# A change to a kernel

A Trainium2 kernel in raw Bass. Each change is traced through the code before it is run; then its result is given, and at the end why.

## The inputs

From the reference program:

~~~python
kernel_name = 'mk_xattn_ffn_d2_seqx_r4_5a370c'
~~~

The reference program's inputs, by name, type and shape:

~~~text
x: float32 [32, 128, 256]
ctx_1024: float32 [32, 128, 256]
mask_BxS_bk1: bool [32, 128]
L0_ffn_w12: float32 [8, 1024, 256]
L0_ffn_w3: float32 [8, 256, 512]
L0_ffn_gate_w: float32 [8, 256]
L1_ffn_w1: float32 [1024, 256]
L1_ffn_b1: float32 [1024]
L1_ffn_w2: float32 [256, 1024]
L1_ffn_b2: float32 [256]
~~~

## The kernel

This version passes the check below. Parts that the changes do not touch are left out, as marked.

~~~python
from contextlib import ExitStack
import concourse.bass as bass
from concourse import mybir
ALU = mybir.AluOpType
ACT = mybir.ActivationFunctionType
DT = mybir.dt
F32, F32R, F16, BF16 = DT.float32, DT.float32r, DT.float16, DT.bfloat16
I32, U32, U8 = DT.int32, DT.uint32, DT.uint8
AX_X = mybir.AxisListType.X
P = 128
T = 32
D = 256
DC = D // P
E = 8
H = 512
HC = H // P
F = 1024
FC = F // P
Q = 4
NQ = T // Q
R = 2 * Q
# ... lines 22 to 29 left out
TOKENS = PAD + 2 * T * P
# ... lines 31 to 33 left out
READ = 8
LN_EPS = 1e-5
RMS_EPS = 1e-6
QUANT_EPS = 1e-5
# ... lines 38 to 45 left out
HUGE = 3e38
def after(eng, sem, count):
    if not (isinstance(count, int) and count <= 0):
        eng.wait_ge(sem, count)
# ... lines 50 to 57 left out
        self.eng, self.sem, self.start, self.n = eng, sem, start, 0
# ... lines 59 to 101 left out
NORM_N = MOMENTS_N + 1 + RSQRT_N
def at_tile(step, i, k, behind):
    shift, kk = divmod(k - behind, R)
    ii = i + shift
    if not isinstance(ii, int) or 0 <= ii < NR:
        step(ii, kk)
def build(nc, x, turned, c_rows, c_turned, mask, w12, w3, gate, w1, b1, w2, b2, out):
    z_rows = nc.dram_tensor("z_rows", (Z_ROWS, ZW // 2), I32, kind="Internal").ap()
    token_rows = nc.dram_tensor("rows_of_tokens", (TOKENS, D), F32, kind="Internal").ap()
    b1_rows = nc.dram_tensor("b1_part_rows", (2, F), F32, kind="Internal").ap()
    whole = ExitStack()
    with whole:
        def sbw(name, shape, dt):
            return whole.enter_context(nc.sbuf_tensor(name, shape, dt))
        def sem(name):
            return whole.enter_context(nc.semaphore(name))
        PS = whole.enter_context(nc.psum_tensor("banks", [P, 8, 512], F32))
        X1 = sbw("x_rows", [P, T, D], F32)
# ... lines 120 to 125 stand in the diff
            return moe.enter_context(nc.sbuf_tensor(name, shape, dt))
        W12 = sbm("w12_parts", [P, E, 2, DC, 2 * H], F16)
        W3H = sbm("w3_high", [P, E, HC, D], F32R)
        W3L = sbm("w3_low", [P, E, HC, D], F32R)
# ... lines 130 to 141 stand in the diff
            def _(sp):
                first_layer[0](sp)
                second_layer[0](sp)
            @block.gpsimd
            def _(pool):
                first_layer[1](pool)
                second_layer[1](pool)
            @block.scalar
            def _(act):
                first_layer[2](act)
                second_layer[2](act)
            @block.tensor
            def _(pe):
                first_layer[3](pe)
                second_layer[3](pe)
            @block.vector
            def _(dve):
                first_layer[4](dve)
                second_layer[4](dve)
def raw_w12(W12, w12_raw, e):
    if e == E - 1:
        return w12_raw[:, :]
# ... lines 164 to 166 left out
def layer0(nc, sem, sbm, PS, X1, ident, ident16, rowmask, W12, W3H, W3L, w12_raw, wsc, blk_exp, blk_row,
           blk_inv, z_rows, token_rows, xd, turned, gate, mask, w12, w3):
    first = sbm("first", [P, T, E], F16)
    second = sbm("second", [P, T, E], F16)
    pos = sbm("places", [P, T, 2], F32)
    dl = sbm("gaps", [P, T], F32)
    told_in = sbm("told_in", [P, NB, 4], F32)
    blk_code = sbm("blk_code", [P, NB], F32)
    spill = sbm("spill_rows", [P, NB], F32)
    hit, aim, share = (sbm(n, [P, READ], F32) for n in ("hits", "aims", "shares"))
    weight = sbm("row_weights", [P, NB], F32)
    dest = sbm("row_tokens", [P, NB], U32)
    shift = sbm("shift", [P, E + 1], F32)
    nil = sbm("zero_rows", [P, ZW // 2], F32)
    st = ExitStack()
    with st:
        def sb(name, shape, dt=F32):
            return st.enter_context(nc.sbuf_tensor(name, shape, dt))
# ... lines 185 to 189 left out
        ones = sb("ones", [P, P])
# ... lines 191 to 197 left out
        gT = sb("gate_T", [P, DC, E])
# ... lines 199 to 229 left out
        rows_in = [sem(f"x_in{g}") for g in range(NQ)]
        zeroed = sem("second_rows_zeroed")
        c_in = [sem("c_in0"), sem("c_in1")]
# ... lines 233 to 236 left out
        x_stat, y_made, norms_made = sem("x_stat"), sem("y_made"), sem("norms_made")
# ... lines 238 to 260 left out
        for b, (x0, x1, z0, z1) in enumerate(batches):
# ... lines 262 to 268 left out
        x_stat_step.update({t - 14: (t, t + 1) for t in range(20, T)})
        z_step = {t: t + 7 if t < 4 else t + 9 for t in range(T - 9)}
        z_step.update({T - 9 + n: T + n // 2 for n in range(4)})
        z_step.update({T - 5 + n: T + 2 + (n + 1) // 2 for n in range(5)})
# ... lines 273 to 276 left out
        for t0, t1 in ROUTES:
            cuts = [t0] + [t for t in range(t0 + 1, t1) if t % ZP == 0] + [t1]
            pieces.append(list(zip(cuts[:-1], cuts[1:])))
        pieces_done = [sum(len(p) for p in pieces[:r + 1]) for r in range(len(ROUTES))]
        route_of = {t: r for r, (t0, t1) in enumerate(ROUTES) for t in range(t0, t1)}
        STEPS = T + 6
        SQUARE0 = 14
        def x_row(t):
            return X1[:, t, :]
        def raw12(e):
            return raw_w12(W12, w12_raw, e)
        def part12(e, part):
            return part_w12(W12, e, part)
        if True:
            def sync0(sp):
                def load_x(g):
                    sp.dma_start(X1[:, Q * g:Q * g + Q, :], xd[:, Q * g:Q * g + Q, :]).then_inc(rows_in[g], 16)
                def load_c(h):
                    after(sp, sc_made, 2 * h - 2)
                    after(sp, xg_made, h - 1)
                    u = h % 2
                    sp.dma_start(cT[:, 2 * u:2 * u + 2, :], turned[:, 2 * h:2 * h + 2, :]).then_inc(c_in[u], 16)
# ... lines 299 to 305 left out
                load_c(0)
                load_c(1)
                for g in range(1, 4):
                    load_x(g)
                for s in range(T):
                    if s % 2 == 0 and s // 2 + 2 < T // 2:
                        load_c(s // 2 + 2)
# ... lines 313 to 320 left out
                _, tail = nc.values_load_multi_w_load_instructions(
                    tail_row[0:1, :], engines=(mybir.EngineType.SP,), min_val=0, max_val=SPARE - P,
                    skip_runtime_bounds_check_because="a region's first row and its count of rows, at most the number of rows")
# ... lines 324 to 328 left out
            def pool0(pool):
                pool.memset(ones[:, :], 1.0).then_inc(ones_made, 1)
                pool.memset(ident[:, :], 0.0).then_inc(ones_made, 1)
                pool.wait_ge(ones_made, 2)
                pool.affine_select(out=tri[:, :], in_=ones[:, :], compare_op=ALU.is_ge, fill=0.0,
                                   base=0, pattern=[[1, P]], channel_multiplier=-1).then_inc(made, 1)
                pool.affine_select(out=ident[:, :], in_=ident[:, :], compare_op=ALU.not_equal, fill=1.0,
                                   base=0, pattern=[[-1, P]], channel_multiplier=1).then_inc(made, 1)
                pool.wait_ge(made, 2)
                pool.tensor_copy(ident16[:, :], ident[:, :]).then_inc(made, 1)
                pool.tensor_copy(ones16[:, :], ones[:, :]).then_inc(made, 1)
                pool.affine_select(out=lower16[:, :], in_=ones[:, :], compare_op=ALU.is_gt, fill=0.0,
# ... lines 341 to 374 left out
            def act0(act):
                a = nc.scalar
                def square(n):
                    e, half = divmod(n, 2)
                    act.wait_ge(w12_in[e], 16)
                    cols = slice(half * 2 * H, (half + 1) * 2 * H)
# ... lines 381 to 391 left out
                def make_y(t):
                    after(act, qp_made, t - (Q - 1))
                    act.wait_ge(norms_made, NORM * (batch_x[t] + 1))
# ... lines 395 to 397 left out
                def make_z(t):
                    after(act, zl_made, t - 1)
                    act.wait_ge(norms_made, NORM * (batch_z[t] + 1))
# ... lines 401 to 423 left out
            def pe0(pe):
                def scores(t):
                    after(pe, sm_made, t - 1)
                    pe.wait_ge(c_in[t // 2 % 2], 16 * (t // 4) + 16)
                    bank = PS[:, t % 2, 0:P]
                    for c in range(DC):
                        chunk = cT[:, t % Q, c * P:(c + 1) * P]
                        pe.matmul(bank, chunk, chunk, start=(c == 0), stop=False)
                    pe.matmul(bank, ident16[:, :], ident16[:, :], start=False, stop=True).then_inc(sc_made, 1)
                def gate_x(t):
                    n = t // 2
                    after(pe, xg_kept, n - 1)
                    pe.wait_ge(c_in[n % 2], 16 * (n // 2) + 16)
                    for u in range(2):
                        for c in range(DC):
                            mm = pe.matmul(PS[:, 4 + n % 2, u * E:(u + 1) * E],
                                           cT[:, (t + u) % Q, (DC + c) * P:(DC + c + 1) * P], gT[:, c, :],
                                           start=(c == 0), stop=(c == DC - 1))
                    mm.then_inc(xg_made, 1)
# ... lines 443 to 450 left out
                def rank(r):
# ... lines 452 to 458 left out
                    for t in range(t0, t1):
                        mm = pe.matmul(bank[:, (t + 1 - t0) * E:], ones16[:, :],
                                       both[:, t:t + 1, :].broadcast_to([P, t1 - t, E]),
                                       start=False, stop=(t == t1 - 1), skip_group_check=True)
                    mm.then_inc(ranked, 1)
                pe.wait_ge(made, 14)
                pe.wait_ge(g_in, 16)
                for c in range(DC):
                    mm = pe.matmul(PS[:, 7, 0:E], ones[:, :], gT[:, c, :], start=(c == 0), stop=(c == DC - 1))
                mm.then_inc(g_summed, 1)
                pe.wait_ge(set_up, SET_UP)
                for s in range(STEPS):
# ... lines 471 to 476 left out
                    if s == T + 2:
                        pe.wait_ge(sm_made, T)
                        pe.wait_ge(squared, 2 * E)
                        pe.matmul(PS[:, 0, 0:2 * E], ones[:, :], ss[:, :], start=True, stop=True).then_inc(totalled, 1)
                    if s - 2 in route_end:
                        rank(route_end.index(s - 2))
            def dve0(dve):
# ... lines 484 to 499 left out
                def gate_y(t):
                    after(dve, qp_made, t - 2)
                    dve.wait_ge(xg_kept, t // 2 + 1)
                    dve.wait_ge(norms_made, NORM * (batch_x[t + 1] + 1))
# ... lines 504 to 508 left out
                def scale_gaps(r):
# ... lines 510 to 513 left out
                    dve.wait_ge(norms_made, NORM * (b + 1))
# ... lines 515 to 518 left out
                def norms(b):
# ... lines 520 to 525 left out
                    ch = Chain(dve, norms_made, NORM * b)
# ... lines 527 to 573 left out
                def scale():
                    ch = Chain(dve, scaled, 0)
                    dve.wait_ge(totalled, 1)
                    sums = PS[:, 0, 0:2 * E].rearrange("p (e two) -> p e two", two=2)
                    ch.link(v.tensor_reduce(tot[:, :], sums, AX_X, ALU.add))
# ... lines 579 to 591 left out
                def low_w(e):
                    dve.wait_ge(w_high, e + 1)
                    after(dve, w_low, 3 * e - 1 if e else 0)
                    for half in range(2):
                        cols = slice(half * 2 * H, (half + 1) * 2 * H)
# ... lines 597 to 601 left out
                def choose(r):
# ... lines 603 to 628 left out
                    ch.post(v.scalar_tensor_tensor(out=a2[:, 0:n, :], in0=first[:, tt, :], scalar=-HUGE,
# ... lines 630 to 636 left out
                def put_down(r):
# ... lines 638 to 647 left out
                    for k, hot_k in enumerate((first, second)):
# ... lines 649 to 666 left out
                def block_tables():
# ... lines 668 to 675 left out
                    ch.link(v.tensor_tensor_scan(bend, ones[:, 0:E], nblk, 0.0, ALU.mult, ALU.add))
# ... lines 677 to 697 left out
                for b, (x0, x1, z0, z1) in enumerate(batches):
# ... lines 699 to 704 left out
                v.scalar_tensor_tensor(out=gT[:, :, :], in0=gT[:, :, :], scalar=1.0 / Z_SCALE,
                                       in1=gmean[:, :].unsqueeze(1).broadcast_to([P, DC, E]), op0=ALU.mult,
                                       op1=ALU.subtract).then_inc(set_up, 1)
                dve.wait_ge(m_in, 16)
                v.tensor_scalar(rowmask[:, :], mf[:, :], -NEG_BIG, NEG_BIG, ALU.mult, ALU.add).then_inc(set_up, 1)
# ... lines 710 to 719 left out
                for s in range(STEPS):
# ... lines 721 to 732 left out
                    for t in range(*x_stat_step.get(s, (0, 0))):
# ... lines 734 to 741 left out
                    for t in z_tiles.get(s - 1, ()):
# ... lines 743 to 758 left out
    with st:
        def sb(name, shape, dt=F32):
            return st.enter_context(nc.sbuf_tensor(name, shape, dt))
        win = sb("w12_of_block", [P, 2, 2, DC, 2 * H], F16)
        zturn = sb("z_turned", [P, ZB, 2 * DC, P], F16)
        s = sb("silu_T", [P, H])
        g = sb("hidden_T", [P, H])
        gh = sb("hidden_T_high", [P, 2, H], F32R)
        gl = sb("hidden_T_low", [P, 2, H], F32R)
# ... lines 768 to 777 left out
        def block_values(eng, table, j, most):
            _, found = nc.values_load_multi_w_load_instructions(
                table[0:1, j:min(j + READ, NB)], engines=(eng,), min_val=0, max_val=most,
                skip_runtime_bounds_check_because="sums of counts that are at most the number of rows or experts")
            return found
        if True:
            def sync1(sp):
# ... lines 785 to 790 left out
                by_token = token_rows[PAD:, :].rearrange("(n t p) d -> p n t d", n=2, p=P)
                def lay_out(g):
                    sp.dma_start(by_token[:, 0, Q * g:Q * g + Q, :], X1[:, Q * g:Q * g + Q, :]).then_inc(rows_in[g], 16)
# ... lines 794 to 809 left out
            def pool1(pool):
                def prepare(e):
                    ch = Chain(pool, w_steps, 20 * (e - PRE))
                    raw = raw_w12(W12, w12_raw, e)
                    high, low = (part_w12(W12, e, part) for part in range(2))
                    for n in range(4):
                        cols = slice(n * H, (n + 1) * H)
                        ch.link(pool.tensor_tensor(raw[:, cols], raw[:, cols], wsc[:, e:e + 1].broadcast_to([P, H]), ALU.mult))
# ... lines 818 to 825 left out
                def hand_out(j):
# ... lines 827 to 829 left out
                    pool.indirect_dma_start(token_rows[:, :], bass.IndirectOffsetOnAxis(ap=dest[:, j:j + 1], axis=0),
                                            X1[:, j % T, :], None, compute_op=ALU.add).then_inc(moved_out[j % ZP], 16)
# ... lines 832 to 841 left out
            def pe1(pe):
# ... lines 843 to 848 left out
                def up(j, u):
                    for half, made in ((0, h1_made), (1, h2_made)):
                        for hc in range(HC):
                            at = half * H + hc * P
                            n = 0
                            for c in range(DC):
                                for zp, wp in ((0, 0), (1, 0), (0, 1)):
                                    k = zp * DC + c
                                    mm = pe.matmul(PS[:, 1 + half + 2 * u, hc * P:(hc + 1) * P],
                                                   win[:, u, wp, c, at:at + P], zturn[:, j % ZB, k, :],
                                                   start=(n == 0), stop=(n == 3 * DC - 1))
                                    n += 1
                        mm.then_inc(made, 1)
                def down(j, u, e):
# ... lines 863 to 865 left out
                    for c in range(HC):
                        for gg, w in ((gh, W3L), (gh, W3H), (gl, W3H)):
                            mm = pe.matmul(PS[:, 6 + u, 0:D], gg[:, u, c * P:(c + 1) * P],
# ... lines 869 to 873 left out
                    mm.then_inc(yo_made, 1)
# ... lines 875 to 893 left out
            def act1(act):
# ... lines 895 to 904 left out
                def keep_y(j, u):
# ... lines 906 to 911 left out
                    a.activation(X1[:, j % T, :], PS[:, 6 + u, 0:D], ACT.Copy, scale=weight[:, j:j + 1]).then_inc(ye_made, 1)
# ... lines 913 to 973 left out
                    if j + 1 < NB:
                        rest_g(j + 1, 1 - u)
                    if (j + 2) % READ == 0 and j + 2 < NB:
                        weigh((j + 2) // READ)
        def sync(sp):
            sync0(sp)
            sync1(sp)
        def gpsimd(pool):
            pool0(pool)
            pool1(pool)
        def scalar(act):
            act0(act)
            act1(act)
        def tensor(pe):
            pe0(pe)
            pe1(pe)
        def vector(dve):
            dve0(dve)
# ... lines 992 to 998 stand in the diff
            return st.enter_context(nc.sbuf_tensor(name, shape, dt))
        w1q = sb("w1_ternary", [P, DC, F], F16)
        w2q = sb("w2_ternary", [P, FC, D], F16)
        wmean = sb("w_means", [P, 2])
        wmore = sb("w_means_by_step", [P, 2])
        magic = sb("magic", [P, 3])
        b3 = sb("b1_parts", [P, F], F32R)
        b2b = sb("b2_rows", [P, D])
        st3 = sb("x3_moments", [P, T, 6])
        low_sel = sb("mid_shares", [P, 2], F16)
        one16 = sb("ones16_ffn", [P, P], F16)
# ... lines 1010 to 1016 stand in the diff
        sums = sb("abs_sums", [P, 2])
        rec = sb("w_scales", [P, 2])
        rows = sb("expert_rows_in", [P, RB, D])
        qT = sb("q_T", [P, 2, D])
        qs = sb("q_neg", [P, R, D])
        ne = sb("neg_scores", [P, Q, P])
        least = sb("neg_max", [P, Q])
        pr = sb("exps", [P, Q, P])
        pT = sb("exps_T", [P, 2, P])
        total = sb("exp_sums", [P, Q])
# ... lines 1027 to 1032 stand in the diff
        c_in = [sem(f"c1_in{k}") for k in range(R)]
        r_in = [sem(f"rows_in{k}") for k in range(R)]
        w_in = [sem("w1_in"), sem("w2_in")]
        w_summed, w_total, scales_made, magic_made, w_round, w_sign = (sem("w_" + n) for n in (
            "summed", "totalled", "scales", "magic", "rounded", "ternary"))
        x2_own, x2_stat, norms_made, q_made = (sem("a1_" + n) for n in ("x2", "x2_stat", "norms", "q"))
        qt_made, qt_kept, sc_made, ne_made, p_made = (sem("a1_" + n) for n in (
            "q_turned", "q_turned_kept", "scores", "neg_scores", "exps"))
# ... lines 1041 to 1050 stand in the diff
        t1 = sb("x_rounded", [P, Q, D])
        x1T = sb("x_steps_T", [P, 2, DC * P], F16)
        h = sb("hidden_ffn", [P, R, F])
        junk = sb("squares", [P, F], BF16)
        t2 = sb("h_rounded", [P, Q, F])
        hT = sb("h_steps_T", [P, 2, FC * P], F16)
        fin = sb("rows_out", [P, Q, D])
        fmean, fvar, frst, ftmp = (sb("ffn_" + n, [P, T]) for n in ("mean", "var", "rst", "tmp"))
        am, al, be, am2, k1, k2, ss = (sb("ffn_" + n, [P, R]) for n in (
            "amax", "alpha", "beta", "amax2", "k1", "k2", "squares"))
        a1, ar, ial, a2, r2, v2, tm2, ah = (sb("ffn_" + n, [P, Q]) for n in (
            "clip", "scaled", "alpha_inv", "clip2", "rst2", "var2", "tmp2", "scaled2"))
        ial3 = sb("ffn_alpha_inv_parts", [P, Q, 3], F32R)
        ialT = sb("ffn_alpha_inv_T", [P, 2, Q * P], F32R)
        w_mid, w2_mid = sem("w_mid_sums"), sem("w2_mid_parts")
        fnorms, d_made, xb_made, am_made, t1_made, links1 = (sem("f_" + n) for n in (
            "norms", "centred", "x_b2", "amax", "x_rounded", "links1"))
        xt_made, xt_kept, h_made, gelu_made, sq_made, am2_made = (sem("f_" + n) for n in (
            "xt_made", "xt_kept", "h_psum", "gelu", "squares", "amax2"))
        links2, t2_made, ht_made, ht_kept, y_made, fin_made = (sem("f_" + n) for n in (
            "links2", "h_rounded", "ht_made", "ht_kept", "y_psum", "final"))
        o_out = [sem(f"out_stored{k}") for k in range(Q)]
        bt_made, bt_kept = sem("f_alpha_turned"), sem("f_alpha_kept")
# ... lines 1074 to 1080 stand in the diff
            return bass.ds(R * i + k, 1)
        def x_row(i, k):
# ... lines 1083 to 1088 stand in the diff
                    sp.dma_start(X1[:, Q * g:Q * g + Q, :], by_token[:, 0, Q * g:Q * g + Q, :]).then_inc(x_in[g], 16)
                def load_rows(t):
                    after(sp, x2_own, sums_done[t - R] if t >= R else 0)
                    sp.dma_start(rows[:, t % RB, :], by_token[:, 1, t, :]).then_inc(r_in[t % R], 16)
# ... lines 1093 to 1099 stand in the diff
                sp.dma_start(b1c[:, :], b1.rearrange("(p c) -> p c", c=F // P)).then_inc(b1_moved, 16)
                load_x(0)
                for t in range(Q):
                    load_rows(t)
                load(0)
                load_x(1)
                for t in range(Q, R):
                    load_rows(t)
                    load(t - Q + 1)
                load_x(2)
                for t in range(R, R + Q):
                    load_rows(t)
                load(Q + 1)
                load(Q + 2)
                load_x(3)
                for t in range(R + Q, 2 * R):
                    load_rows(t)
                load(R - 1)
                sp.wait_ge(b3_made, 2)
                sp.dma_start(b1_rows.rearrange("r (p c) -> p r c", c=F // P), bhl[:, :, :].bitcast(F32)).then_inc(b1_moved, 16)
                sp.dma_start(b2b[:, :], b2.partition_broadcast(P)).then_inc(b_in, 16)
                for t in range(R, T):
# ... lines 1122 to 1129 left out
                    if t == 2 * R:
                        sp.wait_ge(b1_moved, 32)
                        sp.wait_ge(magic_made, 9)
                        sp.dma_start(b3[0:2, :].bitcast(F32), b1_rows[:, :]).then_inc(b1_moved, 16)
                        sp.dma_start(b3[2:3, :].bitcast(F32), b1_rows[0:1, :]).then_inc(b1_moved, 16)
                for t in range(T):
                    sp.wait_ge(fin_made, t + 1)
                    sp.dma_start(od[:, t, :], fin[:, t % Q, :]).then_inc(o_out[t % Q], 16)
# ... lines 1138 to 1140 left out
            def gpsimd(pool):
                pool.wait_ge(steps_done, E + 1)
                pool.memset(ones[:, :], 1.0).then_inc(magic_made, 1)
# ... lines 1144 to 1146 left out
                for n, value in enumerate((-4.0, -2.0)):
                    pool.memset(low_sel[:, n:n + 1], value).then_inc(magic_made, 1)
# ... lines 1149 to 1151 left out
                def centre(t):
                    after(pool, t1_made, t - (R - 1))
                    pool.wait_ge(fnorms, 2 + NORM_N * [t0 <= t < t1 for t0, t1 in NORMED].index(True))
                    pool.tensor_tensor(d[:, t % R, :], X1[:, t, :], fmean[:, t:t + 1].broadcast_to([P, D]), ALU.subtract)\
# ... lines 1156 to 1162 left out
                def add_b2(t):
# ... lines 1164 to 1166 left out
                    pool.tensor_tensor(xb[:, t % R, :], X1[:, t, :], b2b[:, :], ALU.add).then_inc(xb_made, 1)
# ... lines 1168 to 1179 left out
            def scalar(act):
                act.wait_ge(steps_done, E + 1)
                a = nc.scalar
                def make_q(i, k):
                    after(act, qt_made, R * i + (k - (R - 1)))
                    t = R * i + k
                    act.wait_ge(norms_made, LINKS * (norm_of[t] + 1))
                    a.activation(qs[:, k, :], x_row(i, k), ACT.Identity, scale=qsc[:, t:t + 1],
                                 bias=qbi[:, t:t + 1]).then_inc(q_made, 1)
                def keep_turned(i, k):
                    after(act, sc_made, R * i + (k - 1))
                    act.wait_ge(qt_made, R * i + (k + 1))
                    a.activation(qT[:, k % 2, :], PS[:, k % 2, 0:D], ACT.Copy).then_inc(qt_kept, 1)
                def exps(i, k):
                    after(act, pt_made, R * i + (k - 3))
                    after(act, inv_made, R * i + (k - 3))
                    act.wait_ge(ne_made, R * i + (k + 1))
                    a.activation(pr[:, k % Q, :], ne[:, k % Q, :], ACT.Exp, scale=-1.0,
                                 bias=least[:, k % Q:k % Q + 1], accum_out=total[:, k % Q:k % Q + 1]).then_inc(p_made, 1)
                def keep_pt(i, k):
                    after(act, o_made, R * i + (k - 1))
                    act.wait_ge(pt_made, R * i + (k + 1))
                    a.activation(pT[:, k % 2, :], PS[:, 3, 0:P], ACT.Copy).then_inc(pt_kept, 1)
                def wq(n):
                    return (w1q, w2q)[n][:, :, :].rearrange("p c d -> p (c d)")
                def size_w(n):
                    act.wait_ge(w_in[n], 64)
                    a.activation(wq(n), wst[:, n, :], ACT.Abs, accum_out=sums[:, n:n + 1]).then_inc(w_summed, 1)
# ... lines 1208 to 1228 left out
                def keep_xt(t):
                    after(act, h_made, t - 1)
                    act.wait_ge(xt_made, t + 1)
                    a.activation(x1T[:, t % 2, :], PS[:, XT, 0:P].bitcast(F16), ACT.Identity, bias=magic[:, 2:3]).then_inc(xt_kept, 1)
                def keep_b(b):
# ... lines 1234 to 1236 left out
                    a.activation(ialT[0:3, b % 2, :], PS[0:3, BT, :], ACT.Copy).then_inc(bt_kept, 1)
# ... lines 1238 to 1254 left out
                for s in range(T + LATE):
                    if s + 1 < T:
                        keep_xt(s + 1)
                    if 1 <= s <= T:
                        square(s - 1)
                    if s < T:
                        gelu(s)
                    if s % Q == 2 and s + 2 < T:
                        keep_b(s // Q + 1)
                    if 0 <= s - 6 < T:
                        keep_ht(s - 6)
            def tensor(pe):
                pe.wait_ge(steps_done, E + 1)
                def turn(i, k):
                    after(pe, qt_kept, R * i + (k - 1))
                    pe.wait_ge(q_made, R * i + (k + 1))
                    for c in range(DC):
# ... lines 1272 to 1282 stand in the diff
                    after(pe, pt_kept, R * i + k)
                    pe.wait_ge(p_made, R * i + (k + 1))
                    pe.transpose(PS[:, 3, 0:P], pr[:, k % Q, :], ident[:, :]).then_inc(pt_made, 1)
                def product(i, k):
                    after(pe, x3_made, R * i + (k - 1))
                    pe.wait_ge(pt_kept, R * i + (k + 1))
                    pe.matmul(PS[:, 4 + k % 2, 0:D], pT[:, k % 2, :],
                              cs[:, k, :], start=True, stop=True)\
                        .then_inc(o_made, 1)
                def group(i):
                    for k in range(R):
                        at_tile(turn, i, k, 0)
                        at_tile(scores, i, k, 1)
                        at_tile(turn_p, i, k, 2)
                        at_tile(product, i, k, 3)
                        if i == 2 and k in (2, 3):
                            total(k - 2)
# ... lines 1300 to 1311 stand in the diff
                mid_sums()
                group(NR)
                def turn_x(t):
                    after(pe, xt_kept, t)
                    pe.wait_ge(t1_made, t + 1)
                    for c in range(DC):
                        mm = pe.transpose(PS[:, XT, 0:P].bitcast(F16)[:, c * P:(c + 1) * P],
                                          low_half(t1[:, t % Q, c * P:(c + 1) * P]), ident16[:, :])
                    mm.then_inc(xt_made, 1)
                def turn_b(b):
                    pe.wait_ge(links1, L1 * (b + 1))
                    after(pe, bt_kept, b)
                    for n in range(Q):
                        mm = pe.transpose(PS[0:3, BT, n * P:(n + 1) * P], ial3[:, n, :].bitcast(F32), ident[:, :])
                    mm.then_inc(bt_made, 1)
                def up(t):
                    if t % Q == 0:
                        pe.wait_ge(bt_kept, t // Q + 1)
                    after(pe, gelu_made, t)
                    pe.wait_ge(xt_kept, t + 1)
                    for c in range(DC):
# ... lines 1333 to 1335 left out
                    for half in range(2):
                        mm = pe.matmul(PS[:, 1 + half, :], ialT[:, t // Q % 2, (t % Q) * P:(t % Q + 1) * P],
                                       b3[:, half * 512:(half + 1) * 512], start=False, stop=True)
                    mm.then_inc(h_made, 1)
                def turn_h(t):
                    if t == 0:
                        pe.wait_ge(pt_kept, T)
                        pe.wait_ge(x3_made, T)
                    after(pe, ht_kept, t - 1)
                    pe.wait_ge(t2_made, t + 1)
                    for c in range(FC):
                        mm = pe.transpose(PS[:, 3 + t % 2, :].bitcast(F16)[:, c * P:(c + 1) * P],
                                          low_half(t2[:, t % Q, c * P:(c + 1) * P]), ident16[:, :])
                    mm.then_inc(ht_made, 1)
                def down(t):
                    after(pe, fin_made, t - 1)
                    pe.wait_ge(ht_kept, t + 1)
                    bank = PS[:, YS[t % 2], 0:D]
                    pe.matmul(bank, one16[0:2, :], w2mid[0:2, :], start=True, stop=False)
                    for c in range(FC):
# ... lines 1356 to 1366 stand in the diff
                    if s < T:
                        up(s)
                    if s % Q == 1 and s + 3 < T:
                        turn_b(s // Q + 1)
                    if 0 <= s - 7 < T:
                        down(s - 7)
                    if 0 <= s - 5 < T:
                        turn_h(s - 5)
            def vector(dve):
                dve.wait_ge(steps_done, E + 1)
                v = nc.vector
                def sum_own(t):
                    dve.wait_ge(x_in[t // Q], 48)
                    dve.wait_ge(r_in[t % R], 16 * (t // R) + 16)
                    v.tensor_tensor(X1[:, t, :], X1[:, t, :], rows[:, t % RB, :], ALU.add).then_inc(x2_own, 1)
                def moments_x(t):
                    dve.wait_ge(x2_own, sums_done[t])
                    v.bn_stats(stt[:, t, :], X1[:, t, :]).then_inc(x2_stat, 1)
# ... lines 1385 to 1395 stand in the diff
                    yield
                    ch.join()
                    ch.post(v.tensor_scalar(vr, vs, 1.0 / D, LN_EPS, ALU.mult, ALU.add))
                    ch.post(v.tensor_tensor(gs, g, g, ALU.mult))
                    yield
                    ch.join()
                    ch.post(v.scalar_tensor_tensor(out=vr, in0=gs, scalar=0.25, in1=vr, op0=ALU.mult, op1=ALU.add))
                    yield
                    ch.join()
                    ch.post(v.tensor_scalar(r.bitcast(I32), vr.bitcast(I32), -0.5, float(RSQRT_SEED), ALU.mult, ALU.add))
                    yield
                    ch.join()
                    ch.post(v.tensor_tensor(u, r, r, ALU.mult))
                    yield
                    ch.join()
                    ch.post(v.scalar_tensor_tensor(out=u, in0=u, scalar=-0.5, in1=vr, op0=ALU.mult, op1=ALU.mult))
                    yield
                    ch.join()
# ... lines 1414 to 1416 left out
                    ch.post(v.tensor_tensor(u, r, r, ALU.mult))
                    yield
                    ch.join()
                    ch.post(v.tensor_tensor(g, u, vr, ALU.mult))
                    yield
                    ch.join()
                    ch.post(v.scalar_tensor_tensor(out=u, in0=g, scalar=-10.0 / 3.0, in1=g, op0=ALU.add, op1=ALU.mult))
                    yield
                    ch.join()
                    ch.post(v.scalar_tensor_tensor(out=r, in0=u, scalar=5.0, in1=r, op0=ALU.add, op1=ALU.mult))
                    yield
                    ch.join()
                    ch.post(v.tensor_scalar(qsc[:, part], r, -0.375 / 16.0, None, ALU.mult))
                    yield
                    ch.join()
                    ch.post(v.scalar_tensor_tensor(out=qbi[:, part], in0=m, scalar=-0.5, in1=qsc[:, part],
                                                   op0=ALU.mult, op1=ALU.mult))
                    assert ch.n == LINKS
# ... lines 1435 to 1441 stand in the diff
                    dve.wait_ge(p_made, R * i + (k + 1))
                    v.reciprocal(inv[:, k % Q:k % Q + 1], total[:, k % Q:k % Q + 1]).then_inc(inv_made, 1)
                def add_out(i, k):
                    dve.wait_ge(o_made, R * i + (k + 1))
                    dve.wait_ge(inv_made, R * i + (k + 1))
                    v.scalar_tensor_tensor(out=x_row(i, k), in0=PS[:, 4 + k % 2, 0:D], scalar=inv[:, k % Q:k % Q + 1],
                                           in1=x_row(i, k), op0=ALU.mult, op1=ALU.add).then_inc(x3_made, 1)
                def moments_x3(i, k):
                    apart(dve, x3_made, R * i + (k + 1))
                    v.bn_stats(st3[:, at(i, k), :].rearrange("p a s -> p (a s)"), x_row(i, k)).then_inc(x3_stat, 1)
                def group(i):
                    for k in range(R):
                        s = R * i + k
                        chain = coming[CHAIN_AT[s]] if s in CHAIN_AT else iter(())
                        f = normed[FFN_AT[s]] if s in FFN_AT else iter(())
                        at_tile(masked, i, k, 1)
                        for t in taken_at.get(s, ()):
                            sum_own(t)
# ... lines 1460 to 1468 left out
                        for t in taken_at.get(s, ()):
                            moments_x(t)
                        advance(chain, 1 if CHAIN_AT.get(s + 1) == CHAIN_AT.get(s) else LINKS)
                        advance(f, 1 if FFN_AT.get(s + 1) == FFN_AT.get(s) else NORM_N)
                        if s == 21:
                            for n in range(2):
                                mean_of(n)
                        if s == 22:
                            dve.wait_ge(scales_made, 4)
                            v.tensor_scalar(wmore[:, :], wmean[:, :], LOW_STEP / 127.0, None, ALU.mult).then_inc(scales_made, 1)
                        if T - Q <= s < T + Q:
                            largest_x(s - (T - Q))
                        if T <= s < T + Q:
                            advance(first_x, 2)
                def b1_parts():
                    dve.wait_ge(b1_moved, 16)
                    v.tensor_copy(bhl[:, 0, :], b1c[:, :]).then_inc(b3_made, 1)
                    dve.wait_ge(b3_made, 1)
# ... lines 1487 to 1497 stand in the diff
                for t0 in (0, Q):
                    for t in range(t0, t0 + Q):
                        sum_own(t)
                    for t in range(t0, t0 + Q):
                        moments_x(t)
                    if t0 == 0:
                        advance(coming[0], LINKS)
                        b1_parts()
                def ffn_norms(t0, t1, before):
                    cols = slice(t0, t1)
                    ch = Chain(dve, fnorms, before)
                    m, vr, y, u = (a[:, cols] for a in (fmean, fvar, frst, ftmp))
                    dve.wait_ge(x3_stat, t1)
                    ch.post(v.tensor_tensor(m, st3[:, cols, 1], st3[:, cols, 4], ALU.add))
                    ch.join()
                    ch.post(v.tensor_scalar(m, m, 0.5, None, ALU.mult))
                    ch.post(v.tensor_tensor(u, st3[:, cols, 1], st3[:, cols, 4], ALU.subtract))
                    ch.post(v.tensor_tensor(vr, st3[:, cols, 2], st3[:, cols, 5], ALU.add))
# ... lines 1516 to 1533 left out
                def scale_x(b):
# ... lines 1535 to 1543 left out
                    ch.post(v.tensor_scalar(a1[:, :], am[:, cols], QUANT_EPS * (RMS_EPS * LN_EPS) ** 0.5, 1.0 / 127.0,
# ... lines 1545 to 1549 left out
                    ch.post(v.tensor_scalar(al[:, cols], ar[:, :], QUANT_EPS, wmore[:, 0:1], ALU.max, ALU.mult))
# ... lines 1551 to 1564 left out
                def scale_h(b):
# ... lines 1566 to 1569 left out
                    ch.post(v.tensor_scalar(a2[:, :], am2[:, cols], QUANT_EPS * RMS_EPS ** 0.5, 1.0 / 127.0, ALU.max, ALU.mult))
# ... lines 1571 to 1575 left out
                    ch.post(v.tensor_scalar(v2[:, :], ss[:, cols], 1.0 / F, RMS_EPS, ALU.mult, ALU.add))
                    yield
                    yield from rsqrt_steps(v, ch, r2[:, :], v2[:, :], tm2[:, :])
                    ch.join()
                    ch.post(v.tensor_tensor(ah[:, :], am2[:, cols], r2[:, :], ALU.mult))
                    yield
                    ch.join()
                    ch.post(v.tensor_scalar(be[:, cols], ah[:, :], QUANT_EPS, wmore[:, 1:2], ALU.max, ALU.mult))
                    assert ch.n == L2
                def round_h(t):
                    after(dve, ht_made, t - (Q - 1))
                    dve.wait_ge(links2, L2 * (t // Q) + 2)
                    v.tensor_scalar(t2[:, t % Q, :], h[:, t % R, :], k2[:, t % R:t % R + 1], ROUND_LOW, ALU.mult, ALU.add)\
                        .then_inc(t2_made, 1)
                def finish(t):
                    after(dve, o_out[t % Q], 16 * (t // Q))
                    dve.wait_ge(links2, L2 * (t // Q + 1))
                    dve.wait_ge(xb_made, t + 1)
                    dve.wait_ge(y_made, t + 1)
                    v.scalar_tensor_tensor(out=fin[:, t % Q, :], in0=PS[:, YS[t % 2], 0:D], scalar=be[:, t % R:t % R + 1],
# ... lines 1596 to 1602 stand in the diff
                    group(i)
                mid_parts()
                group(NR)
                chain_h, chain_x = iter(()), iter(())
                for s in range(T + LATE):
                    if s % Q == 0 and s + Q < T:
                        advance(chain_x, L1)
                        chain_x = scale_x(s // Q + 1)
                    if s + R < T:
                        largest_x(s + R)
                    advance(chain_x, 1)
                    for t in ([s - 5] if 0 <= s - 5 < T - Q else range(T - Q, T) if s == T + 1 else ()):
                        round_h(t)
                    advance(normed[3], 2 if s < 12 else NORM_N)
                    advance(chain_x, 1)
                    advance(chain_h, 1)
                    if 0 <= s - 1 < T:
                        largest_h(s - 1)
# ... lines 1621 to 1635 left out
def by_columns(a):
    return a.reshape(T, P, DC, P).transpose(3, 0, 2, 1).reshape(P, T, DC * P)
# ... lines 1638 to 1640 left out
def kernel(x, ctx_1024, mask_BxS_bk1, L0_ffn_w12, L0_ffn_w3, L0_ffn_gate_w, L1_ffn_w1, L1_ffn_b1, L1_ffn_w2, L1_ffn_b2):
# ... lines 1642 to 1647 left out
    laid = {
# ... lines 1649 to 1653 left out
        "w12": w12.reshape(E, 2 * H, DC, P).transpose(3, 0, 2, 1).reshape(P, E, DC * 2 * H),
        "w3": w3.reshape(E, D, HC, P).transpose(3, 0, 2, 1),
        "gate": by_chunks(np.asarray(L0_ffn_gate_w)),
        "w1": by_chunks(np.asarray(L1_ffn_w1)),
        "b1": np.asarray(L1_ffn_b1),
        "w2": by_chunks(np.asarray(L1_ffn_w2)),
        "b2": np.asarray(L1_ffn_b2),
# ... lines 1661 to 1670 left out
~~~

## The check

Each version is built for the chip and then run in the instruction-level simulator with its race detector on. The run must end, and the outputs must be finite and agree with the reference within bounds. A version can fail by a data race, a semaphore race, a deadlock, NaN or inf, wrong values, a read of memory that it has not written, or a refusal by the build. The simulator fills memory that was never written with NaN and refuses most reads of bytes that still belong to an earlier tile. The race detector takes semaphore waits and drains, with what follows from them, as order. Queue order serves between TensorE's matmuls and transposes, except in the row-tile case below; on another engine it does not order a compute instruction's write after an earlier compute instruction's read, whatever the distance. It also counts as data races, when nothing orders them, two engines on one PSUM bank and 32-partition quadrant, reads included; two matmuls from different row tiles of one tiling mode into one bank and quadrant; and two Pool instructions in which different Q7 cores both read or both write the same 16 partitions, the cores being counted from each operand's start partition. A wait on an engine's compute instruction covers its earlier compute instructions. Most reads of SBUF or PSUM bytes last written under another tensor's name are refused, padding included.

## Change 1, to the kernel above

~~~diff
--- before.py
+++ after.py
@@ -120,6 +120,7 @@
         ident = sbw("ident", [P, P], F32)
         ident16 = sbw("ident16", [P, P], F16)
         rowmask = sbw("rowmask", [P, T], F32)
+        w12_raw = sbw("w12_last_in", [P, DC * 2 * H], F32)
         moe = ExitStack()
         whole.enter_context(moe)
         def sbm(name, shape, dt):
@@ -130,12 +131,11 @@
         blk_inv = sbm("blk_inv", [P, NB], F32)
         blk_exp = sbm("blk_exp", [P, NB], I32)
         blk_row = sbm("blk_row", [P, NB], I32)
-        w12_raw = sbm("w12_last_in", [P, DC * 2 * H], F32)
         wsc = sbm("w12_scale", [P, E], F32)
         first_layer = layer0(nc, sem, sbm, PS, X1, ident, ident16, rowmask, W12, W3H, W3L, w12_raw, wsc, blk_exp,
                              blk_row, blk_inv, z_rows, token_rows, x, turned, gate, mask, w12, w3)
         moe.close()
-        second_layer = layer1(nc, sem, PS, X1, ident, ident16, rowmask, token_rows, c_rows, c_turned, b1, b1_rows, b2,
+        second_layer = layer1(nc, sem, PS, X1, ident, ident16, rowmask, w12_raw, token_rows, c_rows, c_turned, b1, b1_rows, b2,
                               w1, w2, out, *first_layer[5:])
         with nc.Block() as block:
             @block.sync
@@ -992,7 +992,7 @@
             dve1(dve)
     return sync, gpsimd, scalar, tensor, vector, w_ready, rows_in
 RB = 2 * R
-def layer1(nc, sem, PS, X1, ident, ident16, rowmask, token_rows, cd, ctd, b1, b1_rows, b2, w1, w2, od, steps_done, x_in):
+def layer1(nc, sem, PS, X1, ident, ident16, rowmask, w12_raw, token_rows, cd, ctd, b1, b1_rows, b2, w1, w2, od, steps_done, x_in):
     st = ExitStack()
     with st:
         def sb(name, shape, dt=F32):
@@ -1010,7 +1010,7 @@
         w2mid = sb("w2_mid_parts", [P, D], F16)
         b1c = sb("b1_in", [P, F // P])
         bhl = sb("b1_high_low", [P, 2, F // P], F32R)
-        cs = sb("c1_in", [P, R, D])
+        cs = w12_raw[:, :].rearrange("p (t d) -> p t d", t=R)
         cTs = sb("c1_T_in", [P, R, DC * P])
         ones = sb("ones_ffn", [P, P])
         wst = sb("w_ffn_in", [P, 2, DC * F])
@@ -1027,6 +1027,7 @@
         inv = sb("exp_invs", [P, Q])
         stt = sb("moments1_in", [P, T, 6])
         var, rst, gap = (sb(n, [P, R]) for n in ("vars1", "rstds1", "mean_gaps1"))
+        small = sb("norm_numbers1", [P, Q, R])
         qsc, qbi = sb("q_scales", [P, T]), sb("q_biases", [P, T])
         b_in, b1_moved = sem("b_in"), sem("b1_moved")
         b3_made = sem("b1_parts")
@@ -1041,10 +1042,12 @@
         pt_made, pt_kept, inv_made, o_made, x3_made, x3_stat = (sem("a1_" + n) for n in (
             "pt_made", "pt_kept", "inverse", "out", "x3", "x3_stat"))
         LINKS = 16
-        NORMS = ((0, Q), (Q, R)) + tuple((t, t + R) for t in range(R, T, R))
+        NORMS = ((0, Q), (Q, R), (R, R + Q), (R + Q, 2 * R)) + tuple((t, t + R) for t in range(2 * R, T, R))
         norm_of = [[t0 <= t < t1 for t0, t1 in NORMS].index(True) for t in range(T)]
-        taken_at = {s: [t for t in ((R + s, R + Q + s) if s < Q else (R + Q + s,)) if t < T] for s in range(T)}
-        summed = list(range(R)) + [t for s in range(T) for t in taken_at[s]]
+        taken_at = {n: [R + n] for n in range(Q)}
+        taken_at.update({Q + n: [R + Q + 2 * n, R + Q + 2 * n + 1] for n in range(Q)})
+        taken_at.update({n: [R + Q + n] for n in range(R, T - R - Q)})
+        summed = list(range(R)) + [t for s in range(T) for t in taken_at.get(s, ())]
         sums_done = {t: i + 1 for i, t in enumerate(summed)}
         d = sb("x_centred", [P, R, D])
         xb = sb("x_plus_b2", [P, R, D])
@@ -1074,7 +1077,7 @@
         NORMED = tuple((t, t + R) for t in range(0, T, R))
         L1, L2 = 7, 5 + RSQRT_N
         LATE = 9
-        XT, BT, YS = 7, 6, (5, 0)
+        XT, BT, YS, SC = 7, 6, (5, 0), (2, 6)
         def low_half(a):
             return a.bitcast(F16).rearrange("p (d two) -> p d two", two=2)[:, :, 0]
         def at(i, k):
@@ -1083,6 +1086,12 @@
             return X1[:, at(i, k), :].rearrange("p a d -> p (a d)")
         if True:
             def sync(sp):
+                def load_c(t):
+                    after(sp, o_made, t - (R - 1))
+                    sp.dma_start(cs[:, t % R, :], cd[:, t:t + 1, :]).then_inc(c_in[t % R], 16)
+                sp.wait_ge(steps_done, E)
+                for t in range(R):
+                    load_c(t)
                 sp.wait_ge(steps_done, E + 1)
                 by_token = token_rows[PAD:, :].rearrange("(n t p) d -> p n t d", n=2, p=P)
                 def load_x(g):
@@ -1093,7 +1102,8 @@
                 def load(t):
                     after(sp, o_made, t - (R - 1))
                     sp.dma_start(cTs[:, t % R, :], ctd[:, t:t + 1, :]).then_inc(c_in[t % R], 16)
-                    sp.dma_start(cs[:, t % R, :], cd[:, t:t + 1, :]).then_inc(c_in[t % R], 16)
+                    if t >= R:
+                        load_c(t)
                 def load_w(n, part):
                     cols = slice(part * 512, (part + 1) * 512)
                     sp.dma_start(wst[:, n, cols], (w1, w2)[n].rearrange("p c w -> p (c w)")[:, cols]).then_inc(w_in[n], 16)
@@ -1272,11 +1282,11 @@
                         mm = pe.transpose(PS[:, k % 2, c * P:(c + 1) * P], qs[:, k, c * P:(c + 1) * P], ident[:, :])
                     mm.then_inc(qt_made, 1)
                 def scores(i, k):
-                    after(pe, ne_made, R * i + k)
+                    after(pe, ne_made, R * i + (k - 1))
                     pe.wait_ge(qt_kept, R * i + (k + 1))
                     pe.wait_ge(c_in[k], 32 * i + 32)
                     for c in range(DC):
-                        mm = pe.matmul(PS[:, 2, 0:P], qT[:, k % 2, c * P:(c + 1) * P],
+                        mm = pe.matmul(PS[:, SC[k % 2], 0:P], qT[:, k % 2, c * P:(c + 1) * P],
                                        cTs[:, k, c * P:(c + 1) * P], start=(c == 0), stop=(c == DC - 1))
                     mm.then_inc(sc_made, 1)
                 def turn_p(i, k):
@@ -1300,12 +1310,12 @@
                 def total(n):
                     pe.wait_ge(magic_made, 7)
                     pe.wait_ge(w_summed, n + 1)
-                    pe.matmul(PS[:, 6, n:n + 1], ones[:, :], sums[:, n:n + 1], start=True, stop=True).then_inc(w_total, 1)
+                    pe.matmul(PS[:, 7, n:n + 1], ones[:, :], sums[:, n:n + 1], start=True, stop=True).then_inc(w_total, 1)
                 def mid_sums():
                     pe.wait_ge(w_sign, 2)
                     pe.wait_ge(scales_made, 4)
                     for c in range(FC):
-                        mm = pe.matmul(PS[0:2, 6, 0:D], low_sel[:, :], w2q[:, c, :], start=(c == 0), stop=(c == FC - 1))
+                        mm = pe.matmul(PS[0:2, 7, 0:D], low_sel[:, :], w2q[:, c, :], start=(c == 0), stop=(c == FC - 1))
                     mm.then_inc(w_mid, 1)
                 for i in range(NR):
                     group(i)
@@ -1356,11 +1366,11 @@
                         mm = pe.matmul(bank, hT[:, t % 2, c * P:(c + 1) * P], w2q[:, c, :], start=False, stop=(c == FC - 1))
                     mm.then_inc(y_made, 1)
                 pe.wait_ge(w2_mid, 1)
+                pe.wait_ge(ne_made, T)
                 turn_b(0)
                 turn_x(0)
                 pe.wait_ge(b1_moved, 64)
                 pe.wait_ge(qt_kept, T)
-                pe.wait_ge(ne_made, T)
                 for s in range(T + LATE):
                     if s + 1 < T:
                         turn_x(s + 1)
@@ -1385,11 +1395,12 @@
                 def norms(b):
                     part = slice(*NORMS[b])
                     dve.wait_ge(x2_stat, part.stop)
+                    after(dve, norms_made, LINKS * b)
                     ch = Chain(dve, norms_made, LINKS * b)
                     s_in = stt[:, part, :]
                     n = part.stop - part.start
                     vr, r, g = (a[:, 0:n] for a in (var, rst, gap))
-                    m, u, vs, gs = (PS[:, 7, 256 + R * k:256 + R * k + n] for k in range(4))
+                    m, u, vs, gs = (small[:, k, 0:n] for k in range(4))
                     ch.post(v.tensor_tensor(m, s_in[:, :, 1], s_in[:, :, 4], ALU.add))
                     ch.post(v.tensor_tensor(g, s_in[:, :, 1], s_in[:, :, 4], ALU.subtract))
                     ch.post(v.tensor_tensor(vs, s_in[:, :, 2], s_in[:, :, 5], ALU.add))
@@ -1435,7 +1446,7 @@
                 def masked(i, k):
                     after(dve, p_made, R * i + (k - 3))
                     dve.wait_ge(sc_made, R * i + (k + 1))
-                    v.tensor_scalar(ne[:, k % Q, :], PS[:, 2, 0:P], rowmask[:, at(i, k)], HUGE, ALU.add, ALU.min,
+                    v.tensor_scalar(ne[:, k % Q, :], PS[:, SC[k % 2], 0:P], rowmask[:, at(i, k)], HUGE, ALU.add, ALU.min,
                                     accum_out=least[:, k % Q:k % Q + 1]).then_inc(ne_made, 1)
                 def invert(i, k):
                     after(dve, x3_made, R * i + (k - 3))
@@ -1487,11 +1498,11 @@
                     v.tensor_tensor(bhl[:, 1, :], b1c[:, :], bhl[:, 0, :].bitcast(F32), ALU.subtract).then_inc(b3_made, 1)
                 def mean_of(n):
                     dve.wait_ge(w_total, n + 1)
-                    v.tensor_scalar(wmean[:, n:n + 1], PS[:, 6, n:n + 1], 1.0 / (D * F), QUANT_EPS, ALU.mult, ALU.max)\
+                    v.tensor_scalar(wmean[:, n:n + 1], PS[:, 7, n:n + 1], 1.0 / (D * F), QUANT_EPS, ALU.mult, ALU.max)\
                         .then_inc(scales_made, 1)
                     dve.wait_ge(scales_made, 2 * n + 1)
                     v.reciprocal(rec[:, n:n + 1], wmean[:, n:n + 1]).then_inc(scales_made, 1)
-                CHAIN_AT = {s: b for b, s0 in enumerate((0, 4, 12, 20)) for s in range(s0, s0 + 3)}
+                CHAIN_AT = {s: b for b, s0 in enumerate((0, 4, 7, 12, 20)) for s in range(s0, s0 + 3)}
                 CHAIN_AT = {s: b + 1 for s, b in CHAIN_AT.items()}
                 FFN_AT = {s: n for n, s0 in enumerate((15, 23, 31)) for s in range(s0, s0 + 5)}
                 coming = [norms(b) for b in range(len(NORMS))]
@@ -1596,7 +1607,7 @@
                                            in1=xb[:, t % R, :], op0=ALU.mult, op1=ALU.add).then_inc(fin_made, 1)
                 def mid_parts():
                     dve.wait_ge(w_mid, 1)
-                    v.tensor_copy(w2mid[0:2, :], PS[0:2, 6, 0:D]).then_inc(w2_mid, 1)
+                    v.tensor_copy(w2mid[0:2, :], PS[0:2, 7, 0:D]).then_inc(w2_mid, 1)
                 normed = [ffn_norms(t0, t1, NORM_N * n) for n, (t0, t1) in enumerate(NORMED)]
                 first_x = scale_x(0)
                 for i in range(NR):
~~~

### Trace

**Step 1, the hunks in order.**
- `w12_raw` moves from `sbm` to `sbw`, so it outlives `moe.close()`, and it is passed to `layer1`.
- `cs` becomes a view of `w12_raw`, and the tensor `c1_in` disappears.
- `small` [P, 4, 8] is added.
- `NORMS` goes from five batches to six, and `taken_at` and `summed` are rebuilt.
- `SC = (2, 6)` gives the score banks.
- SP issues `load_c(0..7)` after `steps_done` reaches E. `load` does the `cs` part only for t >= R.
- `scores` waits one tile less and alternates banks. `masked` reads the matching bank.
- `total`, `mid_sums`, `mean_of` and `mid_parts` move from bank 6 to bank 7.
- `pe.wait_ge(ne_made, T)` moves ahead of `turn_b(0)`.
- `norms` gains a wait on `norms_made`, and its four scratch rows move from PSUM bank 7 to SBUF.
- `CHAIN_AT` starts become 0, 4, 7, 12, 20.

**Step 2, size and name of `cs`.** `w12_raw` holds DC*2*H = 2048 fp32 a partition. The view needs R*D = 8*256 = 2048, so it fits exactly. All accesses use the one name `w12_last_in`, so the rule on other names is not touched. Layer 0's live total is the same. Layer 1 loses 8 KiB and gains 8 KiB plus 128 bytes for `small`. The printed layer 1 tensors, X1 included, come to roughly 197 KiB against about 208 KiB usable.

**Step 3, is `w12_raw` free when `steps_done` reaches E?** The last expert's raw weights live there (`if e == E - 1: return w12_raw[:, :]`). Its late user is `prepare` on Pool, which multiplies `raw` in place and makes the parts in a chain. `steps_done` is layer 0's `w_ready`, whose last value is E + 1, which fits one count per expert and one at the end. Its increments stand in left-out lines, so the coverage of the E-th one cannot be read. Nothing printed makes E arrive before `prepare(E - 1)` ends. Only `cs` is written before the E + 1 wait. Everything else that layer 1 writes over closed memory still follows its own engine's wait for `steps_done` E + 1, on SP `sp.wait_ge(steps_done, E + 1)`.

**Step 4, `c_in` counts.** For tile 0, `load_c(0)` adds 16 and `load(0)` adds 16, and `scores` waits for 32. Two DMAs share the semaphore, but 32 is the full sum of both, so an early partial count cannot meet it. For t = 8, both DMAs follow `after(sp, o_made, 1)`, meaning product(0) has read `cs` slot 0. `scores(0)` precedes it on PE and has read `cTs` slot 0. The second trip's target of 64 is again the full sum. For t < 8 the `o_made` count is at most 0 and is skipped.

**Step 5, score banks.** Tile s writes bank 2 for even s and bank 6 for odd s. `after(pe, ne_made, s - 1)` means that masked tiles 0..s-2 are done. Tile 2 waits for 1, so bank 2 has been read by masked(0). Tile 31 waits for 30, so masked(29) has left bank 6. DVE may still read tile s-1, but in the other bank. `qT` slot reuse is guarded by `after(act, sc_made, s - 1)`, and `ne` by `p_made`. Neither depended on the dropped count.

**Step 6, other users of bank 6.** `total` and `mid_sums` have left it. `turn_b(0)` writes bank 6 in partitions 0..2, now after `ne_made` has reached T = 32, so no masked read remains. Can that wait hang? masked(31) is in DVE's `group(NR)` at k = 0 and needs scores(31), which PE issues in its own `group(NR)` before the wait. It is met. `up` writes bank 2 later still.

**Step 7, bank 7.** `norms` no longer touches it. `total(0)` and `total(1)` come at PE steps 18 and 19. Could `mean_of(0)` read while `total(1)` writes, since it waits only for `w_total` 1? At DVE step 21, masked(20) comes first and waits for `sc_made` 21. scores(20) is issued at PE step 21, after `total(1)`, and matmuls complete in order on PE, so the read is behind both writes. `mid_sums` waits for `scales_made` 4, after both reads. `turn_x(0)` stands behind `w2_mid` 1, that is, after `mid_parts` has read bank 7.

**Step 8, the new sum schedule.** Steps 0..3 take 8..11. Steps 4..7 take (12,13), (14,15), (16,17), (18,19). Steps 8..19 take 20..31. Every tile is taken once and in order, so `sums_done[t]` = t + 1. `load_rows(t)` waits for `x2_own` t - 7, so the `r_in` counts stay apart.

Could the pairs outrun the loads? The old table took 16 at step 4 and 19 at step 7. The new one takes 16 and 17 at step 6 and 18 and 19 at step 7, never earlier. Tile 12 falls from step 0 to step 4, so `load_rows(20)` becomes possible at step 4 and is needed at step 8. The exact loop lines on SP are left out. If `load(11)` precedes `load_rows(19)`, it needs `o_made` 4, whose masked(3) is at step 4, before step 7.

**Step 9, batches.** Batch 1 needs `x2_stat` 8, from the prologue. Batch 2 (8..11) starts at step 4 and needs 12, reached at step 3. Batch 3 (12..15) starts at step 7 and needs 16, reached at step 5. Batch 4 (16..23) starts at step 12 and needs 24, reached at step 11. Batch 5 starts at step 20 and needs 32, reached at step 19. The `CHAIN_AT` ranges 0-2, 4-6, 7-9, 12-14 and 20-22 do not overlap.

Users come later: masked(8) is at step 9 with its batch finished at 6; masked(12) at 13 against 9; masked(16) at 17 against 14; masked(24) at 25 against 22. No cycle appears between DVE and `make_q`.

**Step 10, scratch reuse between batches 2 and 3.** Step 6 ends one chain (`advance` with LINKS) and step 7 starts the next over the same `var`, `rst`, `gap` and `small`. The order of one engine's queue would not suffice. `after(dve, norms_made, LINKS * b)` waits for all 16 links of each earlier batch, already issued, so it both orders and terminates. `small[:, k, 0:n]` has k < 4 and n <= 8. Each row is written before its use in the printed lines (m, vs at the start, gs and u later). VectorE inputs in SBUF, all starting at partition 0, are legal.

**Step 11, weighing.** No printed line gives a failure. The riskiest new access is the early `load_c` write into `w12_raw`. `sp.wait_ge(steps_done, E)` closes it if the E-th increment ends the last `prepare`, which the unseen lines must supply. The next riskiest is bank 6 shared by scores and `turn_b`, closed by the moved `ne_made` wait. The forecast is a pass.

Verdict before the run: it passes the check (chance of passing: 83 in 100).

### Result

The version passed the check.

## Why change 1 passed

A near version failed with a data race:

~~~text
RaceCondition: Single-core race (core 0)
WRITE(norm_numbers1) without proper synchronization with prior op READ(norm_numbers1) which is DVE instruction #928, but this WRITE is only synchronized with DVE instructions through #927.
Prior Instruction I-16936 : DVE TensorScalarPtr wait:S[a1_norms]>=47 out=[dt.float32@q_biases_set+8:[[32, 128], [1, 4]]] in=[dt.float32@norm_numbers1_set:[[32, 128], [1, 4]], -0.5, dt.float32@q_scales_set+8:[[32, 128], [1, 4]]] op0=AluOpType.mult reverse0=False op1=AluOpType.mult reverse1=False apply_transpose=False is_tensor_scalar_addr=False is_scalar_tensor_tensor=True is_tensor_tensor_scan=False negate_second_output=False  update:S[a1_norms]++1
[cut]
~~~

From that version to this one:

~~~diff
--- before.py
+++ after.py
@@ -1396,4 +1396,5 @@
                     part = slice(*NORMS[b])
                     dve.wait_ge(x2_stat, part.stop)
+                    after(dve, norms_made, LINKS * b)
                     ch = Chain(dve, norms_made, LINKS * b)
                     s_in = stt[:, part, :]
~~~

The easiest place to break is batch 3 of `norms` (tiles 12 to 15), which starts at step 7, right after batch 2 ends at step 6, over the same `small` rows. Its first post writes `m`; batch 2's last link, `qbi`, reads `m` as `in0`.

The near version lacked only `after(dve, norms_made, LINKS * b)`. Its message names that read: `q_biases_set+8` with four columns is batch 2, and the wait for 47 is 2 * 16 + 15. The read is DVE #928, while the write is ordered only through #927. The message cuts off the writer; it is likely batch 3's `m` post. The added wait is for 48, which includes #928's increment.

The other wait does not help here: `dve.wait_ge(x2_stat, part.stop)` asks for 16, reached by tile 15's `bn_stats` at step 5, before batch 2 ends.

In the kernel before the change, `m`, `u`, `vs` and `gs` lay in PSUM bank 7, and `norms` passed without the added wait. Its batch 2 began at step 4 and waited for `x2_stat` 16, reached at step 3, after batch 1 ended at step 2; a wait covers that engine's earlier instructions.

The deciding rule, stated by the check and applied by the message, is that VectorE queue order does not order a write after an earlier read. Harm on a chip from omitting the wait: not run.

The trace in hindsight. The forecast was right. Step 10 decided it: it saw that batches 2 and 3 share scratch, that queue order would not suffice, and that the wait on `norms_made` covers all 16 links of each earlier batch. Step 9's counts show why the `x2_stat` wait is too early for batch 3: it needs 16, reached at step 5. Step 3 rested on left-out lines for what the E-th `steps_done` increment covers, and part of step 8 on the unseen SP loop; the passing run settles both for the simulator only. Step 11 ranked the early `load_c` and bank 6 above the scratch reuse, though the near version failed on the scratch.

To carry over. When batches of a VectorE chain that share scratch are split or moved closer together, check for each pair that some wait at the later batch's start covers the earlier batch's last read; a wait met before that read does not.
